# A change to a kernel

A Trainium2 kernel in raw Bass. Each change is traced through the code before it is run; then its result is given, and at the end why.

## The inputs

From the reference program:

~~~python
kernel_name = 'mk_early_fusion_d1_tok_img1024_r4_8b0485'
~~~

The reference program's inputs, by name, type and shape:

~~~text
x: float32 [4, 512, 256, 4]
txt: float32 [4, 512, 256]
L0_tok_weight: float32 [256, 4]
L0_tok_weighted_sum: float32 [256, 256]
L0_attn_Wq: float32 [256, 1024]
L0_attn_Wk: float32 [256, 1024]
L0_attn_Wv: float32 [256, 1024]
L0_attn_Wg: float32 [256, 1024]
L0_attn_bg: float32 [1024]
L0_attn_Wo: float32 [1024, 256]
L0_ffn_wqkv: float32 [2, 256, 1536]
L0_ffn_q_scale: float32 [2, 64]
L0_ffn_k_scale: float32 [2, 64]
L0_ffn_wo: float32 [2, 512, 256]
L0_ffn_ln_g: float32 [2, 256]
L0_ffn_ln_b: float32 [2, 256]
L0_ffn_w1: float32 [2, 256, 1364]
L0_ffn_b1: float32 [2, 1364]
L0_ffn_w2: float32 [2, 682, 256]
L0_ffn_b2: float32 [2, 256]
~~~

## The kernel

This version passes the check below. Parts that the changes do not touch are left out, as marked.

~~~python
import concourse.bass as bass
from concourse import mybir
from contextlib import ExitStack
F32 = mybir.dt.float32
F32R = mybir.dt.float32r
BF16 = mybir.dt.bfloat16
I32 = mybir.dt.int32
ALU = mybir.AluOpType
ACT = mybir.ActivationFunctionType
AX = mybir.AxisListType
P = 128
B, N, D = 4, 1024, 256
NIMG = 512
DP = 4
TB = N // P
T = B * TB
KC = D // P
HEADS, DH = 16, 64
INNER = HEADS * DH
PAIRS = HEADS // 2
LH = 8
LINNER = LH * DH
LPAIRS = LH // 2
HID = 682
HC = HID // P
HR = HID - HC * P
GR = 64
# ... lines 28 to 31 left out
MASKED = -1.0e37
LOWEST = -3.0e38
# ... lines 34 to 48 left out
        self.end = nc.sbuf_usable_end
    def place(self, at, end, *wanted):
        out = []
        for name, shape, dt in wanted:
            size = 2 if dt == BF16 else 4
            for n in shape[1:]:
                size *= n
            out.append(self.nc.alloc_sbuf_tensor_at(name, shape, dt, offset=at))
            at += (size + 31) // 32 * 32
            assert at <= end, (name, at, end)
        return out, at
def f32(ap):
    return ap.bitcast(F32)
class Count:
    def __init__(self, sem, credit):
        self.sem, self.credit = sem, credit
    def after(self, n):
        return self.sem, self.credit + n
# ... lines 67 to 70 left out
        self.eng, self.sem, self.base, self.n = eng, sem, 0, 0
# ... lines 72 to 78 left out
    def wait(self):
        self.eng.wait_ge(self.sem, self.base + self.n)
# ... lines 81 to 86 left out
def keep_warm(nc, K, bank, count):
    for _ in range(count):
        nc.tensor.transpose(K.ps[:, bank, 0:P], K.ident[:], K.ident[:])
def rsqrt(nc, chain, out, tmp, val, steps=3):
# ... lines 91 to 99 left out
        self.st, self.n, self.groups, self.mean, self.rstd, self.tmp, self.dev = st, n, groups, mean, rstd, tmp, dev
# ... lines 101 to 106 left out
        mean, rstd, tmp, dev = self.mean, self.rstd, self.tmp, self.dev
# ... lines 108 to 118 left out
    ps = K.ps
# ... lines 120 to 124 left out
    (wh, wl), at = mem.place(
        mem.tail + 8192, mem.end, ("tok_w_hi", [P, NC, D], F32R), ("tok_w_lo", [P, NC, D], F32R))
# ... lines 127 to 325 left out
def attention_phase(nc, s, mem, K, A):
    ps = K.ps
# ... lines 328 to 331 left out
    OC = DH + 1
    PG = PAIRS // 2
    HALF = INNER // 2
    STAGES = TB // 2
    CUTS = (0, 5, 11, 16)
# ... lines 337 to 343 left out
    (kl, kh), at = mem.place(
        mem.wb, mem.wa, ("attn_k_lo", [P, 2, INNER], F32R), ("attn_k_hi", [P, 2, INNER], F32R))
# ... lines 346 to 349 left out
    (qt, ex, oth, otl), _ = mem.place(
        mem.tail, K.attn_xn_at, ("attn_qT", [P, PAIRS, 2 * P], F32), ("attn_exp", [P, 2, 512], F32),
        ("attn_oT_hi", [P, PAIRS, P], F32R), ("attn_oT_lo", [P, PAIRS, P], F32R))
# ... lines 353 to 361 left out
        per, high = (6, 4) if last else (8, 6)
# ... lines 363 to 370 left out
    with nc.Block() as block:
# ... lines 372 to 387 left out
        def _(act):
# ... lines 389 to 400 left out
            def key_high(b, j):
                for half in range(2):
                    act.wait_ge(*s.attn_feat.after(AB * b + 2 * j + half + 1))
                    cols = slice(half * HALF, (half + 1) * HALF)
# ... lines 405 to 470 left out
        def _(dve):
            chain = Chain(dve, s.attn_dve.sem)
            def normalise(b, j):
                tile = next_tile(b, j)
                if j >= 2:
                    dve.wait_ge(*s.attn_t_done.after(xt_fill(b, j - 2) + 1))
                nc.vector.tensor_scalar(xn[:, j % 2, 0:P], H[:, tile, 0:P], mean[:, j:j + 1], rs[:, j:j + 1],
                                        ALU.subtract, ALU.mult)
                nc.vector.tensor_scalar(xn[:, j % 2, P + 1:D], H[:, tile, P + 1:D], mean[:, j:j + 1], rs[:, j:j + 1],
                                        ALU.subtract, ALU.mult).then_inc(s.attn_xn.sem, 1)
            def next_tile(b, j):
                return TB * b + j if isinstance(b, int) else bass.ds(TB * b + j, 1)
            def low(b, j):
                dve.wait_ge(*s.attn_t_hi.after(xt_high(b, j) + 1))
                nc.vector.tensor_tensor(xnl[:, j], xn[:, j % 2], f32(xnh[:, j]), ALU.subtract)
                cols = slice(j * P, (j + 1) * P)
# ... lines 487 to 499 left out
            def key_low(b, j):
                for half in range(2):
                    cols = slice(half * HALF, (half + 1) * HALF)
# ... lines 503 to 523 left out
            def gated(b, u, *groups):
                for g in groups:
                    done = OB * b + 2 * GROUPS * u + 2 * g
                    first, size = CUTS[g], CUTS[g + 1] - CUTS[g]
                    cols = slice(first * P, (first + size) * P)
                    dve.wait_ge(*s.attn_o_full.after(FB * b + GROUPS * u + g + 1))
                    out = ps[:, 4:6, 0:size * OC].rearrange("p e (m c) -> p m e c", c=OC)
                    heads = (lambda v: v[:, 0:2 * size].rearrange("p (m e) -> p m e", e=2).unsqueeze(3))
# ... lines 532 to 648 left out
        def _(pe):
            def xt(b, j):
# ... lines 651 to 657 left out
            def rows(w, tile, bank0, full, free, count, halves=(0, 1)):
                for half in halves:
                    cols = slice(half * HALF, (half + 1) * HALF)
# ... lines 661 to 666 left out
            def keys(b, j):
# ... lines 668 to 671 left out
            def g_products(b, j):
# ... lines 673 to 676 left out
                for c in range(KC):
                    x = slice(c * P, (c + 1) * P)
                    for half in range(2):
                        cols = slice(half * HALF, (half + 1) * HALF)
# ... lines 681 to 705 left out
            def outputs(b, u, g):
# ... lines 707 to 709 left out
                for k in range(CUTS[g], CUTS[g + 1]):
                    which, m, at = k // PAIRS, k % PAIRS, (k - CUTS[g]) * OC
                    for half in range(2):
                        tokens = slice(half * DH, (half + 1) * DH)
# ... lines 714 to 805 left out
            for which, (hi, lo) in enumerate(((oth, otl), (oth2, otl2))):
                pe.wait_ge(*s.attn_t_done.after(fill + 2 + 2 * which))
                pe.wait_ge(*s.attn_t_done.room(fill + 4 + which, 2))
# ... lines 809 to 813 left out
def wait(eng, count, n):
    if not isinstance(n, int) or n > 0:
        eng.wait_ge(*count.after(n))
def local_phase(nc, s, mem, K, A, layer):
    ps, X, H = K.ps, K.X, K.H
# ... lines 819 to 851 stand in the diff
            step(n, n % 2, True, n >= 1, n >= 2, n >= 3)
        loop and loop()
        with eng.Fori(2, T // 2) as p:
# ... lines 855 to 860 left out
    with nc.Block() as block:
        @block.sync
        def _(sp):
# ... lines 864 to 869 left out
            def store(p, r):
                sp.wait_ge(*s.y_done.after(2 * p + r + 1))
# ... lines 872 to 906 stand in the diff
                pool.wait_ge(*s.rnorm.after(t + 1))
                for a in range(2):
                    v = t1[:, a].rearrange("p (h d) -> p h d", d=DH)
                    nc.gpsimd.tensor_tensor(v, v, rn[:, a * LH:(a + 1) * LH].unsqueeze(2).to_broadcast([P, LH, DH]),
                                            ALU.mult).then_inc(s.rotated.sem, 1)
            for t in range(4):
                window(t, t >= 2)
            with pool.Fori(2, T // 2) as p:
                window(2 * p)
                pool.wait_ge(*s.ffn_hi.after(p - 1))
                piece = bass.ds((FW // SPLITS) * (p - 2), FW // SPLITS)
# ... lines 918 to 924 stand in the diff
                tile = bass.ds(t, 1)
                if layer == 0:
                    return nc.scalar.activation(dst, H[:, tile], ACT.Identity, bias=nmr[:, tile], scale=rs[:, tile])
                return nc.scalar.activation(dst, X[:, tile], ACT.Copy)
            def x_copy(t, r):
                normalise(xc[:, r:r + 1], t).then_inc(s.x_copied.sem, 1)
            def x_hi(t, r):
                wait(act, s.x_t, t + 1)
                nc.scalar.activation(xt[:, r, 0, :].rearrange("p (c w) -> p c w", w=XW)[:, :, 0:P],
                                     ps[:, XT, 0:D].rearrange("p (c w) -> p c w", c=KC),
                                     ACT.Copy).then_inc(s.x_hi.sem, 1)
            def exps(t, pair):
                wait(act, s.masked, 4 * t + pair + 1)
                if pair == 0:
# ... lines 939 to 960 stand in the diff
                    wait(act, s.qk_full, n + 1)
                    wait(act, s.sq_summed, n)
                    nc.scalar.activation(sq[:], ps[:, QK:QK + 2], ACT.Square).then_inc(s.squared.sem, 1)
                if b:
                    for k, dst in enumerate((qt[:], kt[:, :, 1 - r])):
                        wait(act, s.qk_t, 2 * (n - 1) + k + 1)
                        nc.scalar.activation(dst, ps[:, TQ + k].rearrange("p (m t) -> p m t", t=P),
                                             ACT.Copy).then_inc(s.qk_done.sem, 1)
# ... lines 969 to 978 stand in the diff
                    x_copy((n + 2) % T, r)
                    if layer == 0:
                        normalise(X[:, bass.ds(n, 1)], n).then_inc(s.x_kept.sem, 1)
# ... lines 982 to 990 stand in the diff
            x_copy(0, 0)
            x_copy(1, 1)
            x_hi(0, 0)
            schedule(act, step, pieces=True, loop=lambda: layer == 0 and act.wait_ge(*s.stats.after(1)))
            for c in range(KC):
                act.wait_ge(*ms.hf.after(c + 1))
                nc.scalar.activation(m_nh[:, 0, c], m_hf[:, c], ACT.Copy).then_inc(ms.n_hi.sem, 1)
        @block.vector
        def _(dve):
            chain = Chain(dve, s.dve.sem)
            def x_lo(t, r):
# ... lines 1002 to 1005 left out
                nc.vector.tensor_scalar(xt[:, r, :, XW - 1:XW], f32(xt[:, 1 - r, :, 2 * XW - 3:2 * XW - 2]), flag, None,
                                        ALU.mult).then_inc(s.x_done.sem, 1)
            def add(n):
# ... lines 1009 to 1012 left out
                nc.vector.tensor_tensor(tile, ps[:, OT:OT + 1, 0:D], tile, ALU.add).then_inc(s.y_done.sem, 1)
# ... lines 1014 to 1025 left out
            def first_norm():
                wait(dve, s.v_full, T)
                for j in range(4):
                    nc.vector.tensor_scalar(m_hn[:, j, 0:P], X[:, j, 0:P], m_mean[:, j:j + 1],
                                            m_rs[:, j:j + 1], ALU.subtract, ALU.mult)
                    done = nc.vector.tensor_scalar(m_hn[:, j, P:D], m_sh[:, 0, j], m_mean[:, j:j + 1], m_rs[:, j:j + 1],
                                                   ALU.subtract, ALU.mult)
                done.then_inc(ms.normed.sem, 1)
            def score(t, h, mask):
# ... lines 1035 to 1042 stand in the diff
                if k == 0:
                    return nc.vector.tensor_scalar(ss[:], ss[:], 1e-24, None, ALU.max)
                if k == 1:
                    return nc.vector.tensor_scalar(rn[:].bitcast(I32), ss[:].bitcast(I32), -0.5, RSQRT_SEED,
# ... lines 1047 to 1052 left out
            LAST = 10
            def one_of(n, *steps):
                return isinstance(n, int) and n in steps
# ... lines 1056 to 1071 stand in the diff
                    wait(dve, s.squared, n + 1)
                    wait(dve, s.summed, n)
                    wait(dve, s.qk_t, 2 * n)
# ... lines 1075 to 1084 left out
                if a:
                    nc.vector.tensor_reduce(ss[:], sq[:].rearrange("p a (h d) -> p (a h) d", d=DH), AX.X,
                                            ALU.add).then_inc(s.sq_summed.sem, 1)
# ... lines 1088 to 1107 left out
                for h in range(LH):
                    if b and not (one_of(n, 1) and h < LH // 2):
                        if h % 4 == 0:
                            wait(dve, s.masked, 4 * (n - 1) + h // 2)
# ... lines 1112 to 1114 left out
                    if a:
                        chain.wait()
                        if 3 + h < LAST:
# ... lines 1118 to 1127 stand in the diff
            if layer == 0:
                dve.wait_ge(*s.const_in.after(16 * len(K.tables(0) + K.signs + K.masks)))
            def late_stats():
                if layer == 0:
                    late = TB * (B - 1)
                    K.tile_stats(late, T).finish(nc, chain)
                    nc.vector.scalar_tensor_tensor(nmr[:, late:T], K.l_mean[:, late:T], -1.0, rs[:, late:T], ALU.mult,
                                                   ALU.mult).then_inc(s.stats.sem, 1)
# ... lines 1136 to 1149 left out
            for c in range(KC):
                dve.wait_ge(*ms.n_t.after(c + 1))
                nc.vector.tensor_scalar(m_hf[:, c], ps[:, c], K.lg[:, layer, c:c + 1], K.lb[:, layer, c:c + 1],
                                        ALU.mult, ALU.add).then_inc(ms.hf.sem, 1)
            last_add()
            for c in range(KC):
                dve.wait_ge(*ms.n_hi.after(c + 1))
                nc.vector.tensor_tensor(m_nl[:, 0, c], m_hf[:, c], f32(m_nh[:, 0, c]), ALU.subtract).then_inc(ms.n_lo.sem, 1)
        @block.tensor
        def _(pe):
# ... lines 1160 to 1165 left out
            def project(r, w, bank):
                cols = slice(w * LINNER, (w + 1) * LINNER)
                for c in range(KC):
                    at = XW * c - c
                    last = matmul3(nc, ps[:, bank], xt[:, r, 0, at:at + P], xt[:, r, 1, at:at + P],
                                   wh[:, c, cols], wl[:, c, cols], c == 0, c == KC - 1)
# ... lines 1172 to 1188 stand in the diff
                wait(pe, s.rotated, 2 * t + 1 + k)
# ... lines 1190 to 1217 stand in the diff
                    wait(pe, s.x_done, n + 1)
                if second:
                    project(1 - r, 2, V).then_inc(s.v_full.sem, 1)
# ... lines 1221 to 1223 left out
                if a:
                    wait(pe, s.turned, n)
                    wait(pe, s.masked, 4 * (n - 1) - 2)
# ... lines 1227 to 1229 left out
                    project(r, 1, QK + 1).then_inc(s.qk_full.sem, 1)
                if b:
                    wait(pe, s.masked, 4 * (n - 1))
                    if second:
                        keep_warm(nc, K, OT, 20)
                    if drain(n, 0):
# ... lines 1236 to 1258 stand in the diff
                    keep_warm(nc, K, V, 8)
                if d:
                    wait(pe, s.o_done, n - 2)
                    for m in range(LPAIRS):
                        cols = slice(m * P, (m + 1) * P)
# ... lines 1264 to 1272 stand in the diff
                if b:
                    wait(pe, s.qk_done, 2 * n)
# ... lines 1275 to 1290 stand in the diff
                        for j in range(4):
                            last = nc.tensor.transpose(ps[:, c, j * P:(j + 1) * P], m_hn[:, j, c * P:(c + 1) * P], K.ident[:])
# ... lines 1293 to 1302 left out
    large, at = mem.place(
        K.mlp_end, mem.end, (n + "shifted", [P, 2, G, P], F32), (n + "hn", [P, G, D], F32),
        (n + "hnT", [P, KC, GT], F32), (n + "hnT_hi", [P, 2, KC, GT], F32R), (n + "hnT_lo", [P, 2, KC, GT], F32R),
        (n + "gelu", [P, 2, GT], F32), (n + "u", [P, 2, GT], F32), (n + "u_hi", [P, 2, GT], F32R),
        (n + "u_lo", [P, 2, GT], F32R), (n + "u_rest", [P, GT // 2], F32),
        (n + "u_rest_hi", [P, GT // 2], F32R), (n + "u_rest_lo", [P, GT // 2], F32R), (n + "xb", [P, G, D], F32))
    assert at <= K.mlp_small
    small, at = mem.place(K.mlp_small, mem.end, (n + "stats", [P, G, 12], F32),
        (n + "mean", [P, G], F32), (n + "rstd", [P, G], F32), (n + "tmp", [P, G], F32), (n + "dev", [P, G, 4], F32))
    assert at <= K.mlp_small_end
    return large + small
def mlp_phase(nc, s, mem, K, A, layer, last_layer):
    ps, X = K.ps, K.X
# ... lines 1316 to 1321 left out
    sh, hn, hf, nh, nl, gl, uf, uh, ul, ufr, uhr, ulr, xb, st, mean, rs, tmp, dev = K.mlp_t[layer]
# ... lines 1323 to 1335 left out
    with nc.Block() as block:
# ... lines 1337 to 1384 left out
        def _(act):
# ... lines 1386 to 1393 left out
            def group(g, r):
                for c in range(C):
                    bank = 2 * (c % 2)
# ... lines 1397 to 1414 left out
        def _(dve):
# ... lines 1416 to 1427 left out
            def normalise(g, r):
                first = G * (g % NG)
                for j in range(G):
                    nc.vector.tensor_scalar(hn[:, j:j + 1, 0:P], X[:, bass.ds(first + j, 1), 0:P], mean[:, j:j + 1],
                                            rs[:, j:j + 1], ALU.subtract, ALU.mult)
                    last = nc.vector.tensor_scalar(hn[:, j, P:D], sh[:, r, j], mean[:, j:j + 1], rs[:, j:j + 1],
                                                   ALU.subtract, ALU.mult)
                last.then_inc(s.normed.sem, 1)
# ... lines 1436 to 1444 left out
            def hidden(c, at, between=None):
                bank, rows, col = 2 * (c % 2), rest(c), c if c < HC else 2 * HC
# ... lines 1447 to 1502 left out
        def _(pe):
# ... lines 1504 to 1510 left out
            def up(g, r, c):
                pe.wait_ge(*s.u.room(C * g + c, 2))
                F = HC * P
                parts = ((c * P, P, 0), (F + c * P, P, 1)) if c < HC else ((2 * F, W1C - 2 * F, 0),)
# ... lines 1515 to 1519 left out
            def down(c, at):
                pe.wait_ge(*s.u_lo.after(at + 1))
                out = [ps[:, 4 + j // 2, j % 2 * D:(j % 2 + 1) * D] for j in range(G)]
                if c < HC:
                    for j in range(G):
                        cols = slice(j * P, (j + 1) * P)
                        last = matmul3(nc, out[j], uh[:, c % 2, cols], ul[:, c % 2, cols], w2h[:, c], w2l[:, c],
                                       c == 0 and j % 2 == 0, False)
                else:
                    for j in range(G // 2):
                        cols = slice(j * P, (j + 1) * P)
                        for u, w, stop in ((uhr, w2h, False), (uhr, w2l, False), (ulr, w2h, True)):
                            for k in range(2):
                                rows = slice(k * GR, k * GR + HR + 1)
# ... lines 1534 to 1605 left out
class LocalCounts:
    def __init__(self, count, first):
# ... lines 1608 to 1619 left out
        self.set = count("set")
        self.ffn_hi = count("ffn_hi")
        self.x_t = count("x_t")
        self.x_hi = count("x_hi")
# ... lines 1624 to 1632 stand in the diff
        self.qk_full = count("qk_full")
        self.squared = count("squared")
        self.v_full = count("v_full")
        self.o_full = count("o_full")
        self.v_done = count("v_done")
        self.qk_done = count("qk_done")
        self.dve = count("dve")
# ... lines 1640 to 1649 stand in the diff
        self.y_done = count("y_done", 4)
        self.based = count("based")
# ... lines 1652 to 1667 left out
class Arrays:
    def __init__(self, aps, out, scratch):
# ... lines 1670 to 1684 left out
        self.ffn_w1 = aps["ffn_w1"]
        self.ffn_w2 = aps["ffn_w2"]
        self.ffn_wo = aps["ffn_wo"]
# ... lines 1688 to 1695 stand in the diff
        self.tok_w = aps["tok_w"]
        self.tok_ws = aps["tok_ws"]
        self.txt = aps["txt"]
        self.x = aps["x"]
def build(nc, names, aps, out):
    mem = Memory(nc)
    ctx = ExitStack()
    with ctx:
        credited = []
        def count(name, credit=0):
            c = Count(ctx.enter_context(nc.semaphore("s_" + name)), credit)
            if credit:
                credited.append(c)
            return c
        K = Kept()
# ... lines 1711 to 1714 left out
        A = Arrays(dict(zip(names, aps)), out,
                   nc.dram_tensor("shifted", [N * B + 1, P], F32, kind="Internal").ap())
        K.ps = ctx.enter_context(nc.psum_tensor("ps", [P, 8, 512], F32))
        (K.H, K.X), _ = mem.place(mem.h, mem.const, ("h", [P, T, D], F32), ("x", [P, T, D], F32))
        (K.ident, K.b1, K.lg, K.lb, K.h_stats), _ = mem.place(
            mem.const, mem.wb, ("ident", [P, P], F32),
            ("ffn_b1", [P, 2, 2 * HC + 1], F32), ("ffn_ln_g", [P, 2, KC], F32),
            ("ffn_ln_b", [P, 2, KC], F32), ("h_stats", [P, T, 6], F32))
        (K.attn_wh, K.attn_wl, K.attn_wv, K.attn_woh, K.attn_wol), K.attn_rest = mem.place(
            mem.wa, mem.norm, ("attn_w_hi", [P, 3, KC, INNER], F32R), ("attn_w_lo", [P, 3, KC, INNER], F32R),
            ("attn_wv", [P, KC, 2 * PAIRS, DH + 1], F32),
            ("attn_wo_hi", [P, PAIRS, D], F32R), ("attn_wo_lo", [P, PAIRS, D], F32R))
        (K.attn_wraw,), at = mem.place(mem.wa + 3 * KC * INNER * 4, mem.norm, ("attn_w_raw", [P, 3, KC, INNER], F32))
        (K.attn_woraw,), _ = mem.place(K.attn_rest - PAIRS * D * 4, mem.norm, ("attn_wo_raw", [P, PAIRS, D], F32))
        wide = [w.rearrange("(c p) n -> c p n", p=P) for w in (A.attn_Wk, A.attn_Wv, A.attn_Wq, A.attn_Wg)]
        K.attn_raw = [[(K.attn_wv[:, c, :, 0:DH], K.attn_wraw[:, k - (k > 1), c])[k != 1] for c in range(KC)]
                      for k in range(4)]
        K.attn_raw = [(raw, [w[c].rearrange("p (h n) -> p h n", n=DH) if k == 1 else w[c] for c in range(KC)])
                      for k, (raw, w) in enumerate(zip(K.attn_raw, wide))]
        K.attn_wo_raw = (K.attn_woraw[:], A.attn_Wo.rearrange("(m p) n -> p m n", p=P))
        (K.attn_xth, K.attn_xtl), K.attn_x_end = mem.place(
            mem.x, mem.const, ("attn_xT_hi", [P, KC, N], F32R), ("attn_xT_lo", [P, KC, N], F32R))
        K.attn_xn_parts = mem.wb + 4 * INNER * 4
        (K.attn_xnh, K.attn_xnl), _ = mem.place(
            K.attn_xn_parts, mem.wa, ("attn_xn_hi", [P, TB, D], F32R), ("attn_xn_lo", [P, TB, D], F32R))
        K.attn_xn_at = mem.tail + 24576
        (K.attn_xn,), _ = mem.place(K.attn_xn_at, mem.end, ("attn_xn", [P, 2, D], F32))
        (K.attn_base,), _ = mem.place(mem.tail, mem.end, ("tok_base", [P, 2, INNER], F32))
        K.attention_s = attention_s
# ... lines 1744 to 1767 left out
        def low_part(eng, engine, s, k, c):
            w = k - (k > 1)
            eng.wait_ge(*s.attn_whi.after(KC * w + c + 1))
            engine.tensor_tensor(K.attn_wl[:, w, c], K.attn_wraw[:, w, c], f32(K.attn_wh[:, w, c]),
                                 ALU.subtract).then_inc(s.attn_wlo.sem, 1)
        K.set_row, K.subtract_base, K.high_part, K.low_part = set_row, subtract_base, high_part, low_part
        (mean, rs, tmp, dev, st), _ = mem.place(
            mem.norm, mem.tail, ("attn_mean", [P, TB], F32), ("attn_rstd", [P, TB], F32),
            ("attn_tmp", [P, TB], F32), ("attn_dev", [P, TB, 2], F32), ("attn_stats", [P, TB, 6], F32))
        K.attn_norm = Stats(st[:], TB, 2, mean[:], rs[:], tmp[:], dev[:])
        F = HC * P
        K.ffn_consts = []
        for layer in range(2):
# ... lines 1781 to 1789 left out
        (K.local_h, K.local_l), _ = mem.place(mem.wb, mem.wa, ("local_w_hi", [P, LW], F32R), ("local_w_lo", [P, LW], F32R))
        (K.local_raw,), _ = mem.place(mem.wb + LW * 4, mem.wa, ("local_w_raw", [P, LW], F32))
        K.qkv_h, K.qkv_l, K.qkv_raw = (w[:, 0:QW].rearrange("p (c n) -> p c n", c=KC)
                                       for w in (K.local_h, K.local_l, K.local_raw))
        K.wo_h, K.wo_l, K.wo_raw = (w[:, QW:LW].rearrange("p (m n) -> p m n", n=D)
                                    for w in (K.local_h, K.local_l, K.local_raw))
        K.local_piece = LW // (T // 4)
        (K.w_h, K.w_l), K.mlp_end = mem.place(mem.wa, mem.norm, ("ffn_w_hi", [P, FW], F32R), ("ffn_w_lo", [P, FW], F32R))
# ... lines 1798 to 1807 left out
        def mlp_loads(layer):
            w1 = A.ffn_w1[layer].rearrange("(c p) n -> p c n", p=P)
            F = HC * P
            return [(K.w1_raw[:, :, 0:F], w1[:, :, 0:F]), (K.w1_raw[:, :, F:2 * F], w1[:, :, HID:HID + F]),
# ... lines 1812 to 1814 left out
                    (K.w2_raw[0:HR, HC, :], A.ffn_w2[layer, F:HID]),
                    (K.w2_raw[HR:HR + 1, HC, :], A.ffn_b2[layer:layer + 1]),
# ... lines 1817 to 1825 stand in the diff
            ("l_rstd", [P, T], F32), ("l_shift", [P, T], F32), ("l_tmp32", [P, T], F32), ("l_dev", [P, T, 2], F32),
# ... lines 1827 to 1834 stand in the diff
                    (K.qks[:, 1, :], A.ffn_k_scale[layer:layer + 1].to_broadcast([P, DH]))]
        def scale_table(k):
# ... lines 1837 to 1851 left out
        with nc.Block() as block:
            @block.gpsimd
            def _(pool):
                for c in credited:
                    pool.sem_inc(c.sem, c.credit)
# ... lines 1857 to 1861 left out
def arrays(inputs):
# ... lines 1863 to 1870 left out
    rows = np.stack([out[name][P] for name in ("attn_Wk", "attn_Wv", "attn_Wq", "attn_Wg")])
# ... lines 1872 to 1879 left out
    both = lambda a, b: np.concatenate([a, b], 1)
    cos = np.stack([both(c * scale, c * scale), both(c / scale, c / scale)], 1)
    sin = np.stack([both(-sn * scale, sn * scale), both(-sn / scale, sn / scale)], 1)
# ... lines 1883 to 1890 stand in the diff
    return out
def kernel(**inputs):
    import numpy as np
# ... lines 1894 to 1897 left out
    aps = [nc.dram_tensor(name, a.shape, mybir.dt.from_np(a.dtype), kind="ExternalInput").ap()
# ... lines 1899 to 1903 left out
~~~

## The check

Each version is built for the chip and then run in the instruction-level simulator with its race detector on. The run must end, and the outputs must be finite and agree with the reference within bounds. A version can fail by a data race, a semaphore race, a deadlock, NaN or inf, wrong values, a read of memory that it has not written, or a refusal by the build. The simulator fills memory that was never written with NaN and refuses most reads of bytes that still belong to an earlier tile.

## Change 1, to the kernel above

~~~diff
--- before.py
+++ after.py
@@ -819,33 +819,36 @@
     wh, wl, woh, wol = K.qkv_h, K.qkv_l, K.wo_h, K.wo_l
     XW = P + 2
     HF = DH // 2
+    REACH = K.REACH
+    LOW, HIGH = slice(0, DH), slice(DH, P)
     ms = K.mlp_s[layer]
-    (xc, xt, sq, t1, t2, qt, kt, vv, pm, pt, on, spread, oth, otl), at = mem.place(
+    (xc, xt, sq, t1, t2, qt, kt, vv, edge, pm, pt, oth, otl), at = mem.place(
         K.mlp_end, mem.end, (f"l{layer}_x", [P, 2, D], F32),
         (f"l{layer}_xT", [P, 2, 2, 2 * XW], F32R), (f"l{layer}_sq", [P, 2, LINNER], F32),
         (f"l{layer}_t1", [P, 2, LINNER], F32), (f"l{layer}_t2", [P, 2, LINNER], F32),
         (f"l{layer}_qT", [P, LPAIRS, P], F32),
         (f"l{layer}_kT", [P, LPAIRS, 2, P], F32), (f"l{layer}_v", [P, 2, LINNER], F32),
-        (f"l{layer}_probs", [P, LPAIRS, 4 * P], F32), (f"l{layer}_probsT", [P, LPAIRS, 4 * P], F32),
-        (f"l{layer}_oT", [P, LINNER], F32), (f"l{layer}_spread", [P, LINNER], F32), (f"l{layer}_oT_hi", [P, LINNER], F32R),
-        (f"l{layer}_oT_lo", [P, LINNER], F32R))
+        (f"l{layer}_edge", [P, 2, LINNER], F32),
+        (f"l{layer}_probs", [P, LPAIRS, 2 * REACH], F32), (f"l{layer}_probsT", [P, 3 * LPAIRS, P], F32),
+        (f"l{layer}_oT_hi", [P, LINNER], F32R), (f"l{layer}_oT_lo", [P, LINNER], F32R))
     assert at <= K.mlp_small
-    (idle, one, ss, rn, tmp, nb, rsum, rinv), at = mem.place(
-        K.local_small, mem.end, (f"l{layer}_idle", [P, 1], F32), (f"l{layer}_one", [P, 1], F32),
+    (idle, ss, rn, tmp, nb, rsum, rinv), at = mem.place(
+        K.local_small, mem.end, (f"l{layer}_idle", [P, 1], F32),
         (f"l{layer}_ss", [P, 2 * LH], F32),
         (f"l{layer}_rnorm", [P, 2 * LH], F32), (f"l{layer}_tmp", [P, 2 * LH], F32),
         (f"l{layer}_negmax", [P, LH], F32), (f"l{layer}_rowsum", [P, LH], F32),
         (f"l{layer}_rowinv", [P, LH], F32))
     assert at <= K.top
-    cos, sin, mask_e, mask_o, prev = K.cos, K.sin, K.mask_e, K.mask_o, K.mask_prev
+    cos, sin, mask_e, mask_o, before_sel = K.cos, K.sin, K.mask_e, K.mask_o, K.mask_sel
     flags, negs, rs, nmr = K.flags, K.negs, K.l_rstd, K.l_shift
     m_sh, m_hn, m_hf, m_nh, m_nl = K.mlp_t[layer][0:5]
     m_st, m_mean, m_rs, m_tmp, m_dev = K.mlp_t[layer][-5:]
     def drain(n, k):
         return isinstance(n, int) and n == T + k
     QK, V, TQ, OT = 0, 2, 3, 7
-    XT, RB = 5, 6
-    PT = (XT, RB, TQ, TQ + 1)
+    XT, PB = 5, 6
+    PT = (TQ, TQ + 1, PB)
+    THIRDS = len(PT)
     def schedule(eng, step, rebase=None, pieces=False, loop=None):
         for n in range(4):
             rebase and rebase(None)
@@ -872,35 +875,56 @@
                 sp.wait_ge(*K.rows_stored[r].after(16 * (layer * T // 2 + p)))
                 sp.dma_start(A.scratch[bass.ds((2 * p + r) * P + 1, P), :].rearrange("(o p) c -> p o c", o=1),
                              X[:, bass.ds(2 * p + r, 1), P:D]).then_inc(K.rows_stored[r].sem, 16)
+            def edge_of(which, w, tokens):
+                for e, rows in enumerate((LOW, HIGH)):
+                    cols = slice(e * LINNER // 2, (e + 1) * LINNER // 2)
+                    sp.dma_start(edge[rows, which, cols], vv[tokens, w, cols]).then_inc(s.edged.sem, 16)
+            def own_edge(t, w):
+                sp.wait_ge(*s.v_done.after(t + 1))
+                edge_of(0, w, LOW)
+            def next_edge(t, w):
+                sp.wait_ge(*s.o_full.after(t + 1))
+                edge_of(1, w, HIGH)
+            sp.wait_ge(*s.set.after(3))
+            own_edge(0, 0)
+            next_edge(0, 0)
             with sp.Fori(0, T // 2 - 2) as p:
                 for r in range(2):
+                    own_edge(2 * p + 1 + r, 1 - r)
                     store(p, r)
+                    next_edge(2 * p + 1 + r, 1 - r)
+            own_edge(T - 3, 1)
             store(T // 2 - 2, 0)
             sp.wait_ge(*s.x_copied.after(T + 2))
             sp.wait_ge(*s.x_t.after(T + 1))
             sp.dma_start(K.mlp_t[layer][0][:, 0], A.scratch[0:4 * P, :].rearrange("(j p) c -> p j c", p=P)
                          ).then_inc(ms.sh_in[0].sem, 16)
+            next_edge(T - 3, 1)
+            own_edge(T - 2, 0)
             store(T // 2 - 2, 1)
+            next_edge(T - 2, 0)
+            own_edge(T - 1, 1)
             store(T // 2 - 1, 0)
             store(T // 2 - 1, 1)
             sp.wait_ge(*K.mlp_in.after(16 * len(K.mlp_loads(layer)) * (layer + 1)))
         @block.gpsimd
         def _(pool):
             nc.gpsimd.memset(xt[:, 1].bitcast(F32), 0.0).then_inc(s.set.sem, 1)
-            nc.gpsimd.memset(one[:], 1.0)
             nc.gpsimd.memset(kt[:, :, 1], 0.0)
             nc.gpsimd.memset(vv[:, 1], 0.0).then_inc(s.set.sem, 1)
+            nc.gpsimd.memset(edge[:], 0.0).then_inc(s.set.sem, 1)
             nc.gpsimd.memset(K.w1_raw[:, :, 2 * HC * P + HR:2 * HC * P + GR], 0.0)
             nc.gpsimd.memset(K.w_raw[:, KC * W1C + HC * D:FW], 0.0).then_inc(s.padded.sem, 1)
-            def spread_out(t):
-                wait(pool, s.r_t, t)
+            def normalise(t):
                 pool.wait_ge(*s.inverted.after(t + 1))
-                wide = rinv[:].unsqueeze(2).to_broadcast([P, LH, DH])
-                nc.gpsimd.tensor_tensor(spread[:].rearrange("p (h d) -> p h d", d=DH), wide,
-                                        one[:].unsqueeze(2).to_broadcast([P, LH, DH]), ALU.mult).then_inc(s.spread.sem, 1)
+                for half in range(2):
+                    heads = slice(half * LH // 2, (half + 1) * LH // 2)
+                    v = pm[:].rearrange("p m (e k) -> p (m e) k", e=2)[:, heads]
+                    nc.gpsimd.tensor_tensor(v, v, rinv[:, heads].unsqueeze(2).to_broadcast([P, LH // 2, REACH]),
+                                            ALU.mult).then_inc(s.normal.sem, 1)
             def window(t, late=True):
                 if late:
-                    spread_out(t - 2)
+                    normalise(t - 2)
                 pool.wait_ge(*s.turned.after(t + 1))
                 nc.gpsimd.tensor_tensor(t1[:], t1[:], t2[:], ALU.add).then_inc(s.summed.sem, 1)
                 pool.wait_ge(*s.summed.after(t + 1))
@@ -918,7 +942,7 @@
                 nc.gpsimd.tensor_tensor(K.w_l[:, piece], K.w_raw[:, piece], f32(K.w_h[:, piece]), ALU.subtract)
                 window(2 * p + 1)
             for t in (T - 2, T - 1):
-                spread_out(t)
+                normalise(t)
         @block.scalar
         def _(act):
             def normalise(dst, t):
@@ -939,22 +963,23 @@
                     wait(act, s.inverted, t)
                 for e in range(2):
                     h = 2 * pair + e
-                    v = pm[:, pair, e * 2 * P:(e + 1) * 2 * P]
+                    v = pm[:, pair, e * REACH:(e + 1) * REACH]
                     last = nc.scalar.activation(v, v, ACT.Exp, bias=nb[:, h:h + 1], scale=-1.0,
                                                 accum_out=rsum[:, h:h + 1])
                 last.then_inc(s.exped.sem, 1)
-            def probs_out(t, pair):
-                wait(act, s.p_t, 4 * t + pair + 1)
-                nc.scalar.activation(pt[:, pair], ps[:, PT[pair]], ACT.Copy).then_inc(s.p_done.sem, 1)
+            def probs_out(t, k):
+                wait(act, s.p_t, THIRDS * t + k + 1)
+                nc.scalar.activation(pt[:, 4 * k:4 * k + 4].rearrange("p b q -> p (b q)"), ps[:, PT[k]],
+                                     ACT.Copy).then_inc(s.p_done.sem, 1)
             def ffn_piece(k):
                 act.wait_ge(*K.mlp_in.after(16 * len(K.mlp_loads(layer)) * (layer + 1)))
                 piece = bass.ds((FW // SPLITS) * k, FW // SPLITS)
                 nc.scalar.activation(K.w_h[:, piece], K.w_raw[:, piece], ACT.Copy).then_inc(s.ffn_hi.sem, 1)
             def step(n, r, a, b, c, d, piece=None):
                 if d:
-                    wait(act, s.o_norm, n - 2)
+                    wait(act, s.o_full, n - 2)
                     wait(act, s.y_full, n - 3)
-                    nc.scalar.activation(oth[:], on[:], ACT.Copy).then_inc(s.o_hi.sem, 1)
+                    nc.scalar.activation(oth[:], ps[:, OT], ACT.Copy).then_inc(s.o_hi.sem, 1)
                 if a and isinstance(n, int) and n == 0:
                     x_hi(n + 1, 1 - r)
                 if a:
@@ -969,10 +994,9 @@
                 if c:
                     wait(act, s.v_full, n - 1)
                     wait(act, s.o_full, n - 2)
-                    nc.scalar.activation(vv[:, r], ps[:, V], ACT.Copy).then_inc(s.v_done.sem, 1)
-                if c:
-                    for pair in range(LPAIRS):
-                        probs_out(n - 2, pair)
+                    nc.scalar.activation(vv[:, r].rearrange("p (e m d) -> p m e d", e=2, d=DH),
+                                         ps[:, V].rearrange("p (m e d) -> p m e d", e=2, d=DH),
+                                         ACT.Copy).then_inc(s.v_done.sem, 1)
                 if piece is not None:
                     ffn_piece(piece)
                 if a:
@@ -982,9 +1006,8 @@
                     if not (isinstance(n, int) and n == 0):
                         x_hi(n + 1, 1 - r)
                 if c:
-                    wait(act, s.r_t, n - 1)
-                    wait(act, s.o_done, n - 2)
-                    nc.scalar.activation(on[:], ps[:, RB], ACT.Copy).then_inc(s.r_out.sem, 1)
+                    for k in range(THIRDS):
+                        probs_out(n - 2, k)
                 if b:
                     for pair in range(LPAIRS):
                         exps(n - 1, pair)
@@ -1035,8 +1058,8 @@
                 pair, e = h // 2, h % 2
                 bank, at = (QK if pair < 2 else TQ) + e, pair % 2 * 2 * P
                 last = nc.vector.tensor_tensor_reduce(
-                    pm[:, pair, e * 2 * P:(e + 1) * 2 * P], ps[:, bank, at:at + 2 * P],
-                    mask[:], -8.0, -LOWEST, ALU.add, ALU.min, nb[:, h:h + 1])
+                    pm[:, pair, e * REACH:(e + 1) * REACH], ps[:, bank, at:at + REACH],
+                    mask[:, e * P:e * P + REACH], -8.0, -LOWEST, ALU.add, ALU.min, nb[:, h:h + 1])
                 if e:
                     last.then_inc(s.masked.sem, 1)
             def rnorm(k):
@@ -1056,16 +1079,16 @@
             def step(n, r, a, b, c, d):
                 mask = mask_o if r == 0 else mask_e
                 if b and r == 1:
-                    chain(nc.vector.tensor_scalar(mask_e[:, P:2 * P], prev[:], negs[:, bass.ds((n - 1) // 2, 1)], None,
-                                                  ALU.add))
+                    chain(nc.vector.scalar_tensor_tensor(mask_e[:], before_sel[:], negs[:, bass.ds((n - 1) // 2, 1)],
+                                                         mask_o[:], ALU.mult, ALU.add))
                 if c:
                     wait(dve, s.exped, 4 * (n - 1))
-                    wait(dve, s.spread, n - 2)
+                    wait(dve, s.normal, 2 * (n - 2))
                     nc.vector.reciprocal(rinv[:], rsum[:]).then_inc(s.inverted.sem, 1)
                 if d:
                     wait(dve, s.o_hi, n - 2)
                     wait(dve, s.y_full, n - 3)
-                    nc.vector.tensor_tensor(otl[:], on[:], f32(oth[:]), ALU.subtract).then_inc(s.o_done.sem, 1)
+                    nc.vector.tensor_tensor(otl[:], ps[:, OT], f32(oth[:]), ALU.subtract).then_inc(s.o_done.sem, 1)
                 if a and one_of(n, 0):
                     x_lo(n + 1, 1 - r)
                 if a:
@@ -1118,10 +1141,6 @@
                             chain.mark(rnorm(3 + h))
                         else:
                             rnorm(LAST).then_inc(s.rnorm.sem, 1)
-                if c:
-                    wait(dve, s.o_full, n - 1)
-                    wait(dve, s.r_out, n - 1)
-                    nc.vector.tensor_tensor(on[:], ps[:, OT], on[:], ALU.mult).then_inc(s.o_norm.sem, 1)
             dve.wait_ge(*s.set.after(1))
             x_lo(0, 0)
             dve.wait_ge(*s.set.after(2))
@@ -1172,17 +1191,16 @@
                 return last
             def score(half, own):
                 bank = QK if half == 0 else TQ
-                reach = (((slice(0, 3 * DH),), (slice(DH, 4 * DH),)) if own else
-                         ((slice(2 * DH, 4 * DH), slice(0, DH)), (slice(0, 2 * DH), slice(3 * DH, 4 * DH))))
+                parts = (((1 - own, slice(0, P)), (own, slice(0, P))), ((own, LOW), (1 - own, HIGH)))
+                places = ((0, DH), (P, 0))
                 for pair in (2 * half, 2 * half + 1):
-                    at = pair % 2 * 2 * P
-                    for part in range(len(reach[0])):
-                        for part_of_q in range(2):
-                            qs, keys = slice(part_of_q * DH, (part_of_q + 1) * DH), reach[part_of_q][part]
+                    for part, place in zip(parts, places):
+                        for qs, (w, keys) in zip((LOW, HIGH), part):
                             for e in range(2):
+                                at = pair % 2 * 2 * P + place[e]
                                 rows = slice(e * DH, (e + 1) * DH)
-                                last = nc.tensor.matmul(ps[qs, bank + e, at + keys.start:at + keys.stop], qt[rows, pair, qs],
-                                                        kt[rows, pair].rearrange("p w t -> p (w t)")[:, keys],
+                                last = nc.tensor.matmul(ps[qs, bank + e, at:at + keys.stop - keys.start],
+                                                        qt[rows, pair, qs], kt[rows, pair, w, keys],
                                                         start=True, stop=True)
                 last.then_inc(s.scored.sem, 1)
             def turned_t(t, k):
@@ -1190,28 +1208,25 @@
                 for m in range(LPAIRS):
                     last = nc.tensor.transpose(ps[:, TQ + k, m * P:(m + 1) * P], t1[:, k, m * P:(m + 1) * P], K.ident[:])
                 last.then_inc(s.qk_t.sem, 1)
-            def probs_t(t, pair):
-                wait(pe, s.exped, 4 * t + pair + 1)
-                for k in range(4):
-                    last = nc.tensor.transpose(ps[:, PT[pair], k * P:(k + 1) * P],
-                                               pm[:, pair, k * P:(k + 1) * P], K.ident[:])
+            def probs_t(t, k):
+                wait(pe, s.normal, 2 * t + (2 if k else 1))
+                for i in range(4):
+                    pair, block = divmod(4 * k + i, 3)
+                    last = nc.tensor.transpose(ps[:, PT[k], i * P:(i + 1) * P],
+                                               pm[:, pair, block * P:(block + 1) * P], K.ident[:])
                 last.then_inc(s.p_t.sem, 1)
-            def values():
+            def values(own):
                 for pair in range(LPAIRS):
-                    for w in range(2):
-                        for e in range(2):
-                            h = 2 * pair + e
-                            last = nc.tensor.matmul(ps[e * DH:(e + 1) * DH, OT, pair * P:(pair + 1) * P],
-                                                    vv[:, w, h * DH:(h + 1) * DH],
-                                                    pt[:, pair, (2 * e + w) * P:(2 * e + w + 1) * P],
-                                                    start=(w == 0), stop=(w == 1))
+                    for half, w in enumerate((1 - own, own)):
+                        tokens = slice(half * DH, (half + 1) * DH)
+                        for kind in range(2):
+                            for e in range(2):
+                                at = e * LINNER // 2 + pair * DH
+                                keys, block = ((vv[:, w, at:at + DH], 2 * e), (edge[:, half, at:at + DH], 1))[kind]
+                                last = nc.tensor.matmul(ps[e * DH:(e + 1) * DH, OT, pair * P + tokens.start:pair * P + tokens.stop],
+                                                        keys, pt[:, 3 * pair + block, tokens],
+                                                        start=(kind == 0), stop=(kind == 1))
                 last.then_inc(s.o_full.sem, 1)
-            def inverses():
-                for pair in range(LPAIRS):
-                    last = nc.tensor.transpose(ps[:, RB, pair * P:(pair + 1) * P],
-                                               spread[:, pair * P:(pair + 1) * P],
-                                               K.ident[:])
-                last.then_inc(s.r_t.sem, 1)
             def step(n, r, a, b, c, d):
                 first, second = (isinstance(n, int) and n == k for k in range(2))
                 if a or b:
@@ -1236,23 +1251,7 @@
                         wait(pe, s.turned, n)
                         keep_warm(nc, K, QK, 20)
                     turned_t(n - 1, 0)
-                if c:
-                    probs_t(n - 2, 0)
-                if b:
                     turned_t(n - 1, 1)
-                if c:
-                    wait(pe, s.r_out, n - 2)
-                    probs_t(n - 2, 1)
-                if c:
-                    for pair in (2, 3):
-                        if b:
-                            wait(pe, s.qk_done, 2 * n - 3 + pair)
-                        else:
-                            wait(pe, s.masked, 4 * (n - 1))
-                        probs_t(n - 2, pair)
-                if b and not second:
-                    wait(pe, s.v_done, n - 1)
-                    project(1 - r, 2, V).then_inc(s.v_full.sem, 1)
                 if drain(n, 1):
                     keep_warm(nc, K, QK, 8)
                 if drain(n, 2):
@@ -1264,9 +1263,10 @@
                         last = matmul3(nc, ps[:, OT, 0:D], oth[:, cols], otl[:, cols], woh[:, m, :], wol[:, m, :],
                                        m == 0, m == LPAIRS - 1)
                     last.then_inc(s.y_full.sem, 1)
+                if b and not second:
+                    wait(pe, s.v_done, n - 1)
+                    project(1 - r, 2, V).then_inc(s.v_full.sem, 1)
                 if a and not first:
-                    if c:
-                        wait(pe, s.p_done, 4 * (n - 2) + 1)
                     x_t(n + 1, 1 - r)
                 if second:
                     keep_warm(nc, K, OT, 18)
@@ -1275,16 +1275,21 @@
                     if a:
                         wait(pe, s.turned, n + 1)
                 if c:
-                    wait(pe, s.spread, n - 1)
-                    wait(pe, s.p_done, 4 * (n - 1))
-                    inverses()
+                    if not b:
+                        wait(pe, s.masked, 4 * (n - 1))
+                    for k in range(THIRDS):
+                        probs_t(n - 2, k)
                 if b:
                     score(0, 1 - r)
+                    if c:
+                        wait(pe, s.p_done, THIRDS * (n - 2) + 2)
                     score(1, 1 - r)
                 if c:
+                    wait(pe, s.p_done, THIRDS * (n - 1))
                     wait(pe, s.v_done, n - 1)
+                    wait(pe, s.edged, 64 * (n - 2) + 32)
                     wait(pe, s.y_done, n - 2)
-                    values()
+                    values(r)
                 if drain(n, 1):
                     pe.wait_ge(*ms.normed.after(1))
                     for c in range(KC):
@@ -1624,9 +1629,7 @@
         self.exped = count("exped")
         self.p_t = count("p_t")
         self.p_done = count("p_done")
-        self.r_t = count("r_t")
-        self.r_out = count("r_out")
-        self.spread = count("spread")
+        self.normal = count("normal")
         self.inverted = count("inverted")
         self.sq_summed = count("sq_summed")
         self.o_hi = count("o_hi")
@@ -1640,10 +1643,10 @@
         self.x_copied = count("x_copied")
         self.x_done = count("x_done")
         self.scored = count("scored")
+        self.edged = count("edged")
         self.masked = count("masked")
         self.o_done = count("o_done")
         self.y_full = count("y_full")
-        self.o_norm = count("o_norm")
 class MlpCounts:
     def __init__(self, count):
         self.normed = count("normed", 1)
@@ -1688,8 +1691,8 @@
         self.ffn_wqkv = aps["ffn_wqkv"]
         self.flags = aps["flags"]
         self.ident = aps["ident"]
-        self.mask_cur = aps["mask_cur"]
-        self.mask_prev = aps["mask_prev"]
+        self.mask = aps["mask"]
+        self.mask_sel = aps["mask_sel"]
         self.negs = aps["negs"]
         self.rope_cos = aps["rope_cos"]
         self.rope_sin = aps["rope_sin"]
@@ -1817,9 +1820,10 @@
                     (K.w2_raw[GR:GR + HR, HC, :], A.ffn_w2[layer, F:HID]),
                     (K.w2_raw[GR + HR:GR + HR + 1, HC, :], A.ffn_b2[layer:layer + 1])]
         K.mlp_small, K.mlp_small_end = 204480, 204864
-        (K.mask_e, K.mask_o, K.mask_prev), K.local_small = mem.place(
-            K.mlp_small_end, mem.end, ("mask_even", [P, 2 * P], F32), ("mask_odd", [P, 2 * P], F32),
-            ("mask_prev", [P, P], F32))
+        K.REACH = P + DH
+        (K.mask_e, K.mask_o, K.mask_sel), K.local_small = mem.place(
+            K.mlp_small_end, mem.end, ("mask_even", [P, K.REACH + P], F32), ("mask_odd", [P, K.REACH + P], F32),
+            ("mask_sel", [P, K.REACH + P], F32))
         K.top = mem.tail + 20544
         (K.cos, K.sin, K.l_mean, K.l_rstd, K.l_shift, K.l_tmp, K.l_dev, K.qks, K.flags, K.negs), _ = mem.place(
             K.top, mem.end, ("rope_c", [P, TB, 2, DH], F32), ("rope_s", [P, TB, 2, DH], F32), ("l_mean", [P, T], F32),
@@ -1827,8 +1831,7 @@
             ("l_qkscale", [P, 2, DH], F32), ("l_flags", [P, T // 2], F32), ("l_negs", [P, T // 2], F32))
         K.quarters = [slice(i, i + LW // 4) for i in range(0, LW, LW // 4)]
         K.signs = [(K.flags[:], A.flags), (K.negs[:], A.negs)]
-        K.masks = [(K.mask_prev[:], A.mask_prev), (K.mask_o[:, P:2 * P], A.mask_cur), (K.mask_e[:, 0:P], A.mask_cur),
-                   (K.mask_o[:, 0:P], A.mask_prev)]
+        K.masks = [(K.mask_o[:], A.mask), (K.mask_sel[:], A.mask_sel)]
         def tables(layer):
             return [(K.cos[:], A.rope_cos), (K.sin[:], A.rope_sin),
                     (K.qks[:, 0, :], A.ffn_q_scale[layer:layer + 1].to_broadcast([P, DH])),
@@ -1883,8 +1886,12 @@
     for name, table in (("rope_cos", cos), ("rope_sin", sin)):
         out[name] = np.ascontiguousarray(table.reshape(TB, P, 2, DH).transpose(1, 0, 2, 3).astype(np.float32))
     i, j = np.arange(P)[:, None], np.arange(P)[None, :]
-    out["mask_prev"] = np.where(i > j, MASKED, 0.0).astype(np.float32)
-    out["mask_cur"] = np.where(i < j, MASKED, 0.0).astype(np.float32)
+    prev, cur = (np.where(hidden, MASKED, 0.0).astype(np.float32) for hidden in (i > j, i < j))
+    low, high = slice(0, DH), slice(DH, P)
+    out["mask"] = np.concatenate([np.concatenate([prev[low], cur[low, low], prev[low]], 1),
+                                  np.concatenate([cur[high], prev[high, high], cur[high]], 1)])
+    edge = np.arange(2 * P + DH)[None, :] // DH == P // DH
+    out["mask_sel"] = ((i < DH) != edge).astype(np.float32)
     first = np.arange(T // 2) % (TB // 2) == 0
     out["flags"] = np.tile(np.where(first, 0.0, 1.0).astype(np.float32), (P, 1))
     out["negs"] = np.tile(np.where(first, MASKED, 0.0).astype(np.float32), (P, 1))
~~~

### Trace

1. The diff, hunk by hunk.
 - Local buffers: `edge` is added; `on`, `spread` and `one` go; `probs` becomes [P,4,384] and `probsT` [P,12,128]. PT becomes banks (3,4,6), and XT (5) is no longer shared.
 - sync: the new `own_edge`/`next_edge` DMAs copy vv to edge and increment `edged`.
 - gpsimd: edge memset with a third `set`; `normalise` multiplies pm by rinv in place and increments `normal`.
 - scalar: oth reads OT directly, vv is stored (e m d), and three `probs_out` run later in the step.
 - vector: masks 192 wide; mask_e by `scalar_tensor_tensor`; otl reads OT.
 - tensor: new score layout, `probs_t` in thirds, new `values`; the early probs block leaves, the V projection moves, waits change.
 - Counters; mask placement (three of [P,320]); mask tables in `arrays`.

2. Does the mask layout match the scores? `places = ((0, DH), (P, 0))` puts e=0 as full 0..127, edge 128..191 and e=1 as edge 0..63, full 64..191. `mask[:, e*P:e*P+REACH]` gives columns 0..191 and 128..319 of [full, edge, full]. Low queries use previous-full and own-low; high queries use own-full and previous-high. `mask_sel` is 1 in low rows off the edge and in high rows on it, exactly the previous-tile entries. All agree.

3. Do the transposed blocks pair with the values? Per pair, block 0 is e0 full, block 1 is e0 edge over e1 edge, block 2 is e1 full. `edge_of` writes e=0 into rows LOW of columns 0..255 and e=1 into rows HIGH of 256..511. The memset leaves the other rows zero, so block 1 contracts only the wanted head. `start=(kind == 0)` for e=0 and e=1 hits partitions 0-63 and 64-127. The Trainium skill's PSUM page puts the clear at bank × quadrant, so the e=1 start does not clear e=0's bits before its kind-1 accumulation. This closes.

4. Can `edged` be met by the wrong DMAs? `own_edge(0)` brings 32, `next_edge(0)` 64, `own_edge(1)` 96; in general own_edge(t) ends at 64t+32. The PE waits for 64(n-2)+32 with t=n-2. `next_edge(t)` waits for `o_full` t+1, after values(t), so nothing further can be in flight to fill that count. The loop ends at t=28 for T=32, then 29, 30 and 31 follow, with slots w=1,0,1. At t=31 the count is 2016, the full total. No early satisfaction.

5. Can vv or edge be overwritten too soon? ACT at step n overwrites tile n-4's vv after `o_full` n-2. Values(n-3) had waited for 64(n-3)+32, which includes next_edge(n-4). `own_edge(t)` follows next_edge(t-1) on sync, whose `o_full` t covers the last reader of edge. The memset precedes the DMAs by `s.set.after(3)`.

6. Normalisation: `reciprocal` waits for `normal` 2(n-2), so the prior rinv is consumed. probs_t k=0 covers pair 0 and pair 1 block 0, all in heads 0..3, and needs 2t+1; k=1,2 need 2t+2. GpSimd touches only SBUF. pm is rewritten only after new scores, which the PE issues after all of `probs_t(n-2)`. The printed lines are consistent.

7. PSUM banks in a middle step, n=10. QK projection waits for masked 34, and turned_t waits for 36. Then probs_t(8) overwrites TQ after `qk_done` 20; `score(1)` waits for p_done 26, so banks 3 and 4 have been copied out. Bank 6 is reused next step, after p_done 27. For OT, ACT's oth read precedes DVE's otl through `o_hi`, and the y matmul waits for `o_done`. These close.

8. Space: large buffers change by +4096 -4096 -4096 = -4096 bytes. The small region grows by 1280-32 = 1248 bytes up to `K.top`; `mem.tail` is not printed, so that total cannot be formed. The shared MLP tiles through nl end at 28672, below the start of edge at 28736, so their overlaps are as before.

9. Which waits left with the removed early block? In the old step, `if c:` ran probs_t(n-2, 0), waiting for exped, and for pairs 2 and 3 with b false did `wait(pe, s.masked, 4 * (n - 1))`. Both stood before `if drain(n, 1): keep_warm(nc, K, QK, 8)`. Now that masked wait sits much later, under `if c: if not b:`, after keep_warm. Is the drain write still ordered?

10. At n=T+1=33, a and b are false, so the x_done, `turned` and masked waits of the a and b branches are skipped. The first printed PE work is eight transposes into `ps[:, 0, 0:128]`. In step 32 the PE issued `score(0)` for tile 31, placing pair 0, e=0 in bank 0 columns 0..191, and pair 1 in columns 256..447. DVE reads them in `score(t,h,mask)` for masked 125 and 126.

11. Does anything before the keep_warm imply masked 126? After score(0), the PE waits in step 32 are p_done 92 and 93, v_done 31, edged 1952 and y_done 30. ACT's `probs_out(30)` precedes `exps(31)` in its step, so p_done says nothing of tile 31's masks. v_done and edged concern tile 30. y_done 30 is the add for tile 29; the DVE step prints its mask loop as its last part, and the removed multiply was the only thing after it, so the add appears to come before the loop (the lines placing it are left out). The three omitted lines near the PE step's head are unseen as well. No printed wait covers DVE's read.

12. Thus the PE may write bank 0, including pair 0's scores, while DVE reads them. The PSUM page says concurrent accesses by two engines to one bank × quadrant collide, and software must order them. At drain(n, 0) the same kind of keep_warm has `wait(pe, s.masked, 4 * (n - 1))` before it; at drain(n, 1) this protection has gone. The later wait for 128 comes after the write.

13. Forecast: layout, edge counts and normalisation hold. The unordered keep_warm write to QK at n=T+1 against DVE's mask reads of tile T-1 is the fault found; wrong values could only follow from it. The unprinted space total is the lesser risk. A data race on PSUM bank 0 is expected.

Verdict before the run: it fails with a data race (chance of passing: 10 in 100).

### Result

The version failed with a data race.

~~~text
PsumBankConflict: PSUM bank conflict (core 0): PE WRITE(ps) and the earlier DVE READ(ps) both use PSUM bank 0, partitions 0-31, and nothing orders them: the earlier instruction is DVE instruction #2209 and engine PE is only synchronized with DVE instructions through #2203.
Prior Instruction I-9708 : DVE TENSOR_TENSOR_REDUCE_ADD_MIN out=[dt.float32@l0_probs_8573_set+384:[[1536, 128], [1, 192]], dt.float32@l0_negmax_8581_set+2:[[8, 128], [1, 1]]] in=[dt.float32@ps_set+256:[[4096, 128], [1, 192]], dt.float32@mask_odd_81_set:[[320, 128], [1, 192]], 300000000000000000000000000000000000000, -8] isa_opcode=174 verify=True op_name=TENSOR_TENSOR_REDUCE_ADD_MIN rd1_en=True subdim=0 shape=CustomDveShape.TTSS imm2=0.0 row=1 perf_max=0 stateful=False 
Current Instruction I-10632 :  PE Matmult out=[dt.float32@ps_set:[[4096, 128], [1, 128]]] in=[dt.float32@ident_51_set:[[128, 128], [1, 128]], dt.float32@ident_51_set:[[128, 128], [1, 128]]] start_tensor_calc=True stop_tensor_calc=True is_transpose=True tile_size=(128, 128) tile_position=(0, 0) 
~~~

## Trying a fix

Steps 9 to 12 found this fault. The PE write is a `keep_warm` transpose at `drain(n, 1)`; DVE #2209 reads `ps_set+256` into `negmax+2`, so it is head 2, pair 1, e=0, in bank 0. PE knows DVE only through #2203. Waiting at the write supplies the lost order.

~~~diff
--- before.py
+++ after.py
@@ -1254,4 +1254,5 @@
                     turned_t(n - 1, 1)
                 if drain(n, 1):
+                    wait(pe, s.masked, 4 * (n - 1))
                     keep_warm(nc, K, QK, 8)
                 if drain(n, 2):
~~~

At n=33 the wait asks for 128, which covers all four pairs of tile 31, including both reads of bank 0. The scores that feed those masks were issued in PE step 32, so no deadlock is seen. The other two `drain` warmings are covered: masked 124 at n=32, and `v_done` 32 from step 33 before bank 2 is written. The remaining risk is a later fault in the drain or in layer 1, where many lines are left out. Chance of passing: 83 in 100.

The patched version passed the check.

The run confirms that the wait orders the warm-up after the mask reads and that no later fault shows in the check; the patched version was not run on a chip. It cures the fault. For bank 0 alone 126 would do, so 128 also holds the warm-up behind pairs 2 and 3. The later `masked` wait at n = 33 now repeats it.

## Why change 1 failed

The deciding rule is on the Trainium skill's PSUM page: two engines on one bank × quadrant must be ordered by software, even where their columns are disjoint. Before the change, the waits in the early probs block protected the warm-up: the one on `masked`, and also those on `exped` in `probs_t`, since ACT waits for `masked` before each pair's exponentials. The page says that such an overlap on a chip raises `PSUM_COLLISION` and mostly gives the reader wrong data.

The trace in hindsight. Steps 9 to 12 decided it and hold. Step 12 stressed pair 0's scores where the message names pair 1's read; both lie in bank 0.

Step 11 rested on left-out lines for the place of the add, and the message settles its doubt about unseen waits. Step 8's 28672 bytes needs G = 4, which is not printed as a constant, and its total against `K.top` could not be formed. The patched version keeps the same placement and passed, so the space suffices.

To carry over. When a change removes or moves a block of an engine's work, list the waits inside it and check every later access by that engine that relied on them, dummy warm-up transposes in drain steps included. In PSUM, compare two engines' accesses by bank and quadrant, since disjoint columns of one bank and quadrant still conflict.
